# A change to a kernel

A Trainium2 kernel in raw Bass. Each change is traced through the code before it is run; then its result is given, and at the end why.

## The inputs

From the reference program:

~~~python
kernel_name = 'mk_gnn_resnorm_d2_gnn_r16_c739b2'
~~~

The reference program's inputs, by name, type and shape:

~~~text
x: float32 [6250, 256]
src: int32 [100000]
dst: int32 [100000]
edge_attr_64: float32 [100000, 64]
L0_gnn_W1: float32 [320, 256]
L0_gnn_b1: float32 [256]
L0_gnn_W2: float32 [256, 256]
L0_gnn_b2: float32 [256]
L0_gnn_Wg: float32 [320, 256]
L0_gnn_bg: float32 [256]
L0_gnn_gamma: float32 [256]
L0_gnn_beta: float32 [256]
L1_gnn_W: float32 [256, 256]
L1_gnn_b: float32 [256]
~~~

## The kernel

This version passes the check below. Parts that the changes do not touch are left out, as marked.

~~~python
import itertools
import math
from contextlib import ExitStack
import numpy as np
import concourse.bass as bass
import concourse.mybir as mybir
P = 128
GROUP = 512
TILES = 4
STEP = 2 * TILES
HOP_SLOTS = 4
HOT_TURNS = 4
# ... lines 13 to 44 left out
def wait_count(engine, semaphore, count):
    if not isinstance(count, int) or count > 0:
        engine.wait_ge(semaphore, count)
class Dense:
    def __init__(self, nodes, edges, blocks):
# ... lines 50 to 57 left out
        self.first, self.last, self.start, self.tile_start = [], [], [0], [0]
        for k in range(SEGMENTS):
            self.first.append(0 if k == 0 else min(u for u, (n, many, _) in enumerate(self.units)
                                                   if self.upper[n + many] >= self.span * k))
            self.last.append(max(u for u, (n, _, _) in enumerate(self.units) if self.lower[n] < self.span * (k + 1)))
# ... lines 63 to 134 left out
def gnn_kernel(nc, x, src, dst, edge_attr, W1, b1, W2, b2, Wg, bg, gamma, beta, Wl, bl, out):
    N, H = x.shape
    E, DE = edge_attr.shape
    KC = H // P
    H2 = 2 * H
# ... lines 140 to 144 left out
    NB = -(-N // P)
# ... lines 146 to 149 left out
    assert KC * P == H and 2 * DE == P and NG % HOP_SLOTS == 0 and R <= P and OVERLAP < GROUP
    assert H2 == 512 and HR > 2 and NC * CHUNK == NB and NB <= P and TAIL % 2 == 0
# ... lines 152 to 166 left out
    p_table = nc.dram_tensor("p_table", (N, H2), F32, kind="Internal").ap()
    hop_table = [nc.dram_tensor(f"hop_table{k}", (N, H2), F16, kind="Internal").ap() for k in range(2)]
    x3_saved = nc.dram_tensor("x3_saved", (NB * P, H), F32, kind="Internal").ap()
    w_l_saved = nc.dram_tensor("w_l_saved", (P, KC * H), F32, kind="Internal").ap()
    counts_saved = nc.dram_tensor("counts_saved", (NM - BLOCKS, P, NB, P), F16, kind="Internal").ap()
    with ExitStack() as ctx:
        def sb(name, shape, dt=F32):
            return ctx.enter_context(nc.sbuf_tensor(name, shape, dt))
        def sem(name):
            return ctx.enter_context(nc.semaphore(name))
        banks = ctx.enter_context(nc.psum_tensor("banks", [P, 8, 512], F32))
        ARENA = 127296
        arena_at = (nc.sbuf_base + 31) // 32 * 32
        sb("arena", [P, (arena_at - nc.sbuf_base + ARENA) // 4 + 1])
        def at(name, offset, shape, dt=F32):
            return nc.alloc_sbuf_tensor_at(name, shape, dt, offset=arena_at + offset).ap()
        x3_room = at("x3_room", 0, [P, NB * H])
        EDGE_AT = 50176
        w_e_hi = at("w_e_hi", EDGE_AT, [P, H2], F32R)
        w_e_lo = at("w_e_lo", EDGE_AT + 2048, [P, H2], F32R)
        w_2_hi = at("w_2_hi", EDGE_AT + 4096, [P, KC, H], F32R)
        w_2_lo = at("w_2_lo", EDGE_AT + 6144, [P, KC, H], F32R)
        bias_in = at("bias_in", EDGE_AT + 8192, [P, H2])
        bias_core = at("bias_core", 111232, [P, H])
# ... lines 191 to 197 stand in the diff
                                for name, places in (("hidden_hi", HIDDEN_HI_AT), ("hidden_lo", HIDDEN_LO_AT)))
        room = at("room", 83456, [P, STEP * HP])
        msg_lo = at("msg_lo", 83456, [P, STEP, H], F32R)
        msg_hi = at("msg_hi", 91712, [P, STEP, HP], F32R)
        p_t = at("p_t", 91712, [P, P_SLOTS, H2])
        wide_i = at("wide_i", 91712, [P, NB * WIDEST], I32)
        ROW = 4 * ND
        def scratch(name, k, dt=F32):
            return at(name, 75264 + k * ROW if k < 3 else 99904 + (k - 3) * ROW, [P, ND], dt)
        src_i, low_i, high_i = (scratch(n, k, I32) for k, n in enumerate(("src_i", "low_i", "high_i")))
        dst_c, high_c, min_c, span_c, dense_a = (scratch(n, k + 3) for k, n in enumerate(
            ("dst_c", "high_c", "min_c", "span_c", "dense_a")))
        dense_b, dense_v, dense_n = (scratch(n, k) for k, n in enumerate(("dense_b", "dense_v", "dense_n")))
        assert 75264 + 3 * ROW <= 83456 and 91712 + 4 * NB * WIDEST <= 99904
        parts = at("parts", 0, [P, NB, H2], F16)
        counts = at("counts", EDGE_AT, [P, NB, PITCH], F16)
        ring = at("ring", EDGE_AT, [P, RING, NB, P], F16)
        LAST_AT, LAST_CODES = EDGE_AT + RING * NB * P * 2, 104608
        x3_rows = at("x3_rows", LAST_AT, [P, 2, CHUNK, H])
        x3_late = at("x3_late", 0, [P, CHUNK, H])
        h_turned_sb = at("h_turned_sb", LAST_AT + 14336, [P, 2, KC, P])
        w_l_turned = at("w_l_turned", LAST_CODES, [P, KC, H])
# ... lines 220 to 224 left out
        (last_scale, last_mean, last_less, last_shift, less_top, sums, lse) = (
            at(n, 115072 + 224 * k, [P, NB]) for k, n in enumerate(
                ("last_scale", "last_mean", "last_less", "last_shift", "less_top", "sums", "lse")))
        NODE_AT, CODES_AT, CODE_ROOM = 102016, 102784, 1824
        assert 91712 + STEP * HP * 4 <= 99968 and NODE_AT + 608 + 8 * CHUNK <= CODES_AT and KC == 2
        assert EDGE_AT + NB * PITCH * 2 <= NODE_AT and LAST_AT + 16384 <= CODES_AT + 1568
        codes_at = [CODES_AT + CODE_ROOM * n for n in range(CODES)]
        codes = [at(f"codes{n}", where, [P, NB * WIDEST], F16) for n, where in enumerate(codes_at)]
        low_hot = [at(f"low_hot{n}", where + 1568, [P, P], F16) for n, where in enumerate(codes_at)]
# ... lines 234 to 289 left out
        agg = sb("agg", [P, NB + 1, HP])
        dinv = sb("dinv", [P, NB])
        dinv_square = sb("dinv_square", [P, NB])
        eps = sb("eps", [P, 1])
        gathered = sb("gathered", [P, 2, TILES, H2])
        start_room = gathered[:, :, :, :].rearrange("p s j n -> p (s j n)")
        w_e = start_room[:, 0:H2]
        w_l = start_room[:, H2:H2 + KC * H].rearrange("p (k n) -> p k n", k=KC)
        w_2 = start_room[:, 2 * H2:3 * H2].rearrange("p (k n) -> p k n", k=KC)
        w_l_store = start_room[:, 3 * H2:3 * H2 + KC * H]
        hop_rows = start_room.bitcast(F16).rearrange("p (s j n) -> p s j n", s=HOP_SLOTS, j=TILES)
        NODE_PIECES, OWN_ROWS = 6 * CHUNK + 27, 3
        NODE_END = NODE_PIECES * NC + 2 * OWN_ROWS
        stats = at("stats", NODE_AT, [P, 2, CHUNK, 6])
        moments = at("moments", NODE_AT + 352, [P, 2, CHUNK, 2])
        squares = at("squares", NODE_AT + 480, [P, 2, CHUNK])
        guess = at("guess", NODE_AT + 544, [P, 2, CHUNK])
        term = at("term", NODE_AT + 608, [P, 2, CHUNK])
        deviation = at("deviation", 106880, [P, 2, 2, CHUNK])
        shift = at("shift", 106880 + 128, [P, 2, CHUNK])
        w_x = room[:, 0:KC * H2].rearrange("p (k n) -> p k n", k=KC)
        msg = room[:, 0:STEP * H].rearrange("p (u n) -> p u n", u=STEP)
# ... lines 312 to 318 stand in the diff
        node_work node_rows node_scaled counts_cleared w_l_stored final_loaded
        slow_begun part_free
        codes_ready column_cleared built strip_ready evac_done column_added
        far_signed far_free far_ready far_spread far_hot far_gathered far_copied
        h_turned h_ready logits_done logit_rows logit_top expd y_added y_stats y_moments lse_ready
        y_deviation y_shift y_ready_act y_ready_dve""".split()
        S = {n: sem(n) for n in names}
        for c in range(NC):
            S[f"x_loaded{c}"] = sem(f"x_loaded{c}")
            S[f"x3_moved{c}"] = sem(f"x3_moved{c}")
            S[f"scaled{c}"] = sem(f"scaled{c}")
        for k in range(2):
            for n in ("hot_ready scattered agg_added slow_hot slow_scattered slow_added multiplied dense_half "
                      "dense_added part_upper part_ready").split():
                S[f"h{k}_{n}"] = sem(f"h{k}_{n}")
            for n in ("p_gathered", "ea_loaded", "hop_stored", "y_stored"):
                S[f"{n}{k}"] = sem(f"{n}{k}")
            for n in range(HOP_SLOTS):
                S[f"h{k}_gathered{n}"] = sem(f"h{k}_gathered{n}")
        for j in range(BLOCKS):
            S[f"counts_kept{j}"] = sem(f"counts_kept{j}")
        for j in range(RING):
# ... lines 341 to 343 left out
        EARLY_LOADS, BIAS_LOADS, SETUP_LOADS, FINAL_LOADS = 2, 2, 9, 2
        FIRST_TILES, PREPARED_FROM = 2, 2
        TABLES_AT = 8
        DENSE_AT, BASES_AT, W_AT = TABLES_AT + 3, TABLES_AT + 4, TABLES_AT + 5
# ... lines 348 to 444 left out
        def dense_until(c):
            return max([i + 1 for i, m in enumerate(late_blocks) if m // CHUNK == c], default=0)
# ... lines 447 to 516 left out
        def in_blocks_of(e, first, width):
            rows = counts[:, :, ds(first, width)]
            return rows if len(plan.banks_of(e)) == 1 else rows.rearrange("p b (h w) -> p b h w", h=2)
        def added(e):
            return min(e, SHARED)
        @block.sync
        def _(sp):
            def load_rows(to, of):
                sp.dma_start(to, of).then_inc(S["rows_loaded"], 16)
            def load_x(c):
                for rows, parts_of, tiles in chunk_pieces(c):
                    sp.dma_start(agg[parts_of, tiles, 0:H], by_block(x, rows)).then_inc(S[f"x_loaded{c}"], 16)
            sp.dma_start(agg[:, 0:FIRST_TILES, 0:H], by_block(x, slice(0, P * FIRST_TILES))).then_inc(S["x_loaded0"], 16)
            sp.dma_start(agg[:, FIRST_TILES:CHUNK, 0:H], by_block(x, slice(P * FIRST_TILES, P * CHUNK))).then_inc(
                S["x_loaded0"], 16)
            pairs = 2 * GROUP
            main, full = EDGE_ROWS * pairs, (R - 1) * pairs
            for rows, index in ((dst_rows, dst), (src_rows, src)):
                load_rows(rows[0:EDGE_ROWS, :, :], index[0:main].rearrange("(r s e) -> r s e", s=2, e=GROUP))
                load_rows(rows[EDGE_ROWS:R - 1, :, :], index[main:full].rearrange("(r s e) -> r s e", s=2, e=GROUP))
                load_rows(rows[R - 1:R, 0, :], index[full:full + GROUP].rearrange("(r e) -> r e", r=1))
                load_rows(rows[R - 1:R, 1, :], index[E - GROUP:E].rearrange("(r e) -> r e", r=1))
            for c in range(1, NC - 1):
# ... lines 540 to 546 stand in the diff
            def load_rows_again(c):
                for rows, parts_of, tiles in chunk_pieces(c):
                    sp.dma_start(x3[parts_of, tiles, :], by_block(x, rows)).then_inc(S[f"x3_moved{c}"], 16)
            def load_ea(i, s):
                g = 2 * i + s
                wait_count(sp, S["ea_turned"], g - 1)
                if isinstance(g, int):
                    e0 = min(GROUP * g, E - GROUP)
                    rows = edge_attr[e0:e0 + GROUP, :]
                else:
                    rows = edge_attr[ds(GROUP * g, GROUP), :]
                sp.dma_start(ea[:, s, :, :], rows.rearrange("(p j) d -> p j d", j=TILES)).then_inc(
                    S[f"ea_loaded{s}"], 16)
            def store_parts(c):
                sp.wait_ge(S["h0_part_ready"], CHUNK * (c + 1))
                for rows, parts_of, tiles in chunk_pieces(c):
                    sp.dma_start(by_block(hop_table[0], rows), parts[parts_of, tiles, :]).then_inc(S["hop_stored0"], 16)
            def store_turned(piece):
                sp.wait_ge(S["h1_part_ready"], turned_until(piece))
                for rows, parts_of, tiles in turned_pieces(piece):
                    sp.dma_start(by_block(hop_table[1], rows), parts[parts_of, tiles, :]).then_inc(S["hop_stored1"], 16)
            def keep_x3(c):
# ... lines 569 to 651 left out
                        load_x3(q)
                    loaded = 2
            for j in range(RING):
                sp.wait_ge(S[f"counts_back{j}"], 16 * len(range(j, KEPT_BLOCKS, RING)))
            for q in range(loaded, NC):
                load_x3(q)
            for s in range(2):
                sp.wait_ge(S[f"y_stored{s}"], 16 * sum(chunk_copies(LAST[q]) for q in range(s, NC, 2)))
        @block.gpsimd
        def _(pool):
            nc.gpsimd.memset(agg[:, NB - 1, :], 0.0).then_inc(S["agg_cleared"], 1)
            nc.gpsimd.memset(ident[:, :], 0.0).then_inc(S["iota_made"], 1)
            nc.gpsimd.iota(iota_i, pattern=[[1, P]], base=0, channel_multiplier=0).then_inc(S["iota_made"], 1)
            nc.gpsimd.iota(block_i, pattern=[[-P, NB]], base=0, channel_multiplier=0).then_inc(S["iota_made"], 1)
            nc.gpsimd.iota(place_i[:, :], pattern=[[1, 1]], base=0, channel_multiplier=1).then_inc(S["iota_made"], 1)
            nc.gpsimd.iota(wide_i, pattern=[[1, NB * WIDEST]], base=0, channel_multiplier=0).then_inc(
                S["iota_made"], 1)
            pool.wait_ge(S["iota_made"], 5)
            nc.gpsimd.affine_select(out=ident[:, :], in_=ident[:, :], compare_op=ALU.not_equal, fill=1.0, base=0,
                                    pattern=[[-1, P]], channel_multiplier=1).then_inc(S["consts_ready"], 1)
            nc.gpsimd.memset(ones[:, :], 1.0).then_inc(S["consts_ready"], 1)
            nc.gpsimd.memset(eps[:, :], EPS).then_inc(S["consts_ready"], 1)
# ... lines 674 to 679 stand in the diff
                    rows = index_rows[0:R, table, 1, :]
# ... lines 681 to 686 stand in the diff
                    wait_count(pool, S[semaphore], each * (n - slots + 1))
                for j in range(TILES):
                    c = TILES * g + j
                    pool.indirect_dma_start(
                        out=rows[:, n % slots, j, :], out_offset=None, in_=table[:, :],
                        in_offset=bass.IndirectOffsetOnAxis(ap=src_t[:, c:c + 1], axis=0),
                    ).then_inc(S[f"{done}{n % slots}"], 16)
            def add_beta(t):
                if t % CHUNK == 0:
                    pool.wait_ge(S[f"x3_moved{t // CHUNK}"], 16 * chunk_copies(t // CHUNK))
# ... lines 697 to 703 stand in the diff
            for g in range(NG):
                gather(p_table, gathered, 2, 0, "p_gathered", (("hidden_product", KC), ("gate_seeded", 2)), g)
                if g in beta_at:
                    add_beta(beta_at.index(g))
            pool.wait_ge(S["hop_stored0"], 16 * all_copies)
            for g in range(DENSE, NG):
                gather(hop_table[0], hop_rows, HOP_SLOTS, DENSE, "h0_gathered", (("h0_scattered", 1),), g)
            pool.wait_ge(S["hop_stored1"], 16 * all_turned)
            for g in range(DENSE, NG):
                gather(hop_table[1], hop_rows, HOP_SLOTS, DENSE, "h1_gathered", (("h1_scattered", 1),), g)
        @block.tensor
        def _(pe):
            pe.wait_ge(S["consts_ready"], 2)
            def turn_x(t):
                if t < CHUNK:
                    if t in (0, FIRST_TILES):
                        pe.wait_ge(S["x_loaded0"], 16 * 2)
                elif t % CHUNK == 0:
# ... lines 722 to 728 stand in the diff
                last.then_inc(S["xa_turned"], 1)
# ... lines 730 to 738 stand in the diff
                    pe.wait_ge(S["rows_made"], 1)
                    if OVERLAP:
                        pe.wait_ge(S["pool_masked"], 2)
                wait_count(pe, S["tables_copied"], table)
                for s in range(2):
                    for j in range(TILES):
                        last = nc.tensor.transpose(banks[:, 6 + s, j * R:(j + 1) * R],
                                                   index_rows[0:R, table, s, j:GROUP:TILES], ident[0:R, 0:R])
                last.then_inc(S["tables_turned"], 1)
            def turn_dense():
                pe.wait_ge(S["tables_copied"], 3)
                for bank, table in ((6, 0), (7, 2)):
                    for n in range(STEP):
                        last = nc.tensor.transpose(
                            banks[:, bank, n * DR:(n + 1) * DR],
                            index_rows[0:DR, table, n // TILES, n % TILES * P:(n % TILES + 1) * P], ident[0:DR, 0:DR])
                last.then_inc(S["dense_turned"], 1)
            def spread_bases():
                pe.wait_ge(S["base_spread"], 1)
                nc.tensor.matmul(banks[:, 4, 0:2 * R], ones[0:R, :], base_rows[0:R, :, :].rearrange("p s r -> p (s r)"),
                                 start=True, stop=True)
                nc.tensor.transpose(banks[0:1, 4, 2 * P:2 * P + R], span_max[0:R, :], ident[0:R, 0:R]).then_inc(
                    S["base_turned"], 1)
                pe.wait_ge(S["min_spread"], 1)
                pe.wait_ge(S["dense_copied"], 1)
                for bank, rows in ((6, min_rows), (7, span_rows)):
                    last = nc.tensor.matmul(banks[:, bank, 0:ND], ones[0:DR, :],
                                            rows[0:DR, :, :].rearrange("p j r -> p (j r)"), start=True, stop=True)
                last.then_inc(S["min_turned"], 1)
            def turn_w():
                pe.wait_ge(S["setup_loaded"], 16 * SETUP_LOADS)
                for o in range(KC):
                    for k in range(KC):
                        at = (k * KC + o) * P
# ... lines 773 to 779 stand in the diff
                    turn_table(t - TABLES_AT)
                if t == DENSE_AT:
                    turn_dense()
                if t == BASES_AT:
# ... lines 784 to 797 stand in the diff
            def turn_ea(turn, s, g):
                pe.wait_ge(S[f"ea_loaded{s}"], 16 * (turn + 1))
                wait_count(pe, S["ea_ready"], g)
                for j in range(TILES // 2):
                    last = nc.tensor.transpose(banks[:, 7, j * P:(j + 1) * P],
                                               ea[:, s, 2 * j:2 * j + 2, :].rearrange("p b d -> p (b d)"), ident[:, :])
                last.then_inc(S["ea_turned"], 1)
            def hidden_product(turn, s, g):
                pe.wait_ge(S["ea_ready"], g + 1)
                pe.wait_ge(S[f"p_gathered{s}"], 16 * TILES * (turn + 1))
                for k in range(KC):
                    columns = slice(k * P, (k + 1) * P)
                    wait_count(pe, S["hidden_ready"], 2 * g + k - 1)
                    nc.tensor.matmul(banks[:, k, :], w_e_hi[:, columns], ea_turned_sb[:, s, :], start=True, stop=False)
                    nc.tensor.matmul(banks[:, k, :], w_e_lo[:, columns], ea_turned_sb[:, s, :], start=False, stop=False)
                    for j in range(TILES):
                        last = nc.tensor.matmul(banks[:, k, turned_at(j)], gathered[:, s, j, columns], ident[:, :],
                                                start=False, stop=j == TILES - 1, is_transpose=True)
                    last.then_inc(S["hidden_product"], 1)
            def gate_product(turn, s, g):
                for half in range(2):
                    pe.wait_ge(S["gate_seeded"], 2 * g + half + 1)
                    for j in range(2 * half, 2 * half + 2):
                        to, lhs = banks[:, 2 + half, j % 2 * H:(j % 2 + 1) * H], ea_turned_sb[:, s, turned_at(j)]
                        nc.tensor.matmul(to, lhs, w_e_hi[:, H:H2], start=False, stop=False, skip_group_check=True)
                        last = nc.tensor.matmul(to, lhs, w_e_lo[:, H:H2], start=False, stop=True, skip_group_check=True)
                    last.then_inc(S["gate_product"], 1)
            def core_product(turn, s, g):
                pe.wait_ge(S["hidden_ready"], KC * (g + 1))
                for half in range(2):
                    pe.wait_ge(S["core_seeded"], 2 * g + half + 1)
                    for j in range(2 * half, 2 * half + 2):
                        products = [(a[s][k][:, turned_at(j)], b[:, k, :]) for k in range(KC)
                                    for a, b in ((hidden_hi, w_2_hi), (hidden_hi, w_2_lo), (hidden_lo, w_2_hi))]
                        for n, (lhs, rhs) in enumerate(products):
                            last = nc.tensor.matmul(banks[:, 4 + half, j % 2 * H:(j % 2 + 1) * H], lhs, rhs,
                                                    start=False, stop=n == len(products) - 1, skip_group_check=True)
# ... lines 835 to 876 left out
            def build(e):
                of = plan.banks_of(e)
                wait_count(pe, S["evac_done"], plan.last_in_banks(e) + 1)
                for a in tile_entries[e]:
# ... lines 881 to 885 left out
                    for n, bank in enumerate(of):
# ... lines 887 to 893 left out
            with pe.If(in_order):
                edge_steps(scatter, False)
                pe.wait_ge(S["hidden_ready"], KC * NG)
# ... lines 897 to 901 left out
            def multiply(m, b):
# ... lines 903 to 909 left out
                last = nc.tensor.matmul(banks[:, 4 + m % 2, 0:H2], counts[:, b, P * (m % BLOCKS):P * (m % BLOCKS + 1)],
# ... lines 911 to 915 left out
            def multiply_late(step):
# ... lines 917 to 933 left out
                last = nc.tensor.matmul(banks[:, late_bank(i), 0:H2], pairs_of, parts[:, b, :], start=place_in == 0,
# ... lines 935 to 954 left out
            def turn_h(n):
# ... lines 956 to 960 left out
                for k in range(KC):
# ... lines 962 to 964 left out
            def logits(n):
# ... lines 966 to 969 left out
                for k in range(KC):
                    last = nc.tensor.matmul(banks[:, logit_bank(n), 0:H], h_turned_sb[:, n % 2, k, :],
                                            w_l_turned[:, k, :], start=k == 0, stop=k == KC - 1)
# ... lines 973 to 1004 left out
            def gather_far(k, g):
                for j in range(TILES):
# ... lines 1007 to 1010 left out
                    def add_block(b, first, final):
                        pe.wait_ge(S["far_hot"], NB * n + b + 1)
                        for at_part in range(2):
                            rows = block_of(parts, b, H2)[:, H * at_part:H * (at_part + 1)]
# ... lines 1015 to 1022 left out
            def scatter_everywhere(k, g, spread_by, rows_of):
                pe.sem_inc(S["slow_begun"], 1)
                with pe.Fori(0, NB) as w:
                    pe.wait_ge(S[f"h{k}_slow_hot"], g * NB + w + 1)
                    for j in range(TILES):
                        of = rows_of(j)
                        for n, rows in enumerate(of):
# ... lines 1030 to 1061 left out
                    hop(k)
                with pe.Else():
                    hop_anywhere(k)
            for half in range(2 * SPARSE, last_half):
                last_stage(half)
        @block.scalar
        def _(act):
            def load(to, of, done):
                act.dma_start(to, of).then_inc(S[done], 16)
            for n, w in enumerate((W1, Wg)):
                cols = slice(n * H, (n + 1) * H)
                load(w_x[:, :, cols], w[0:H, :].rearrange("(k p) n -> p k n", p=P), "wx_loaded")
            load(bias_in[:, 0:H], b1.partition_broadcast(P), "bias_loaded")
            load(bias_in[:, H:H2], bg.partition_broadcast(P), "bias_loaded")
            for n, w in enumerate((W1, Wg)):
                cols = slice(n * H, (n + 1) * H)
                load(w_e[0:DE, cols], w[H:H + DE, :], "setup_loaded")
                load(w_e[DE:P, cols], w[H:H + DE, :], "setup_loaded")
            load(w_2, W2.rearrange("(k p) n -> p k n", p=P), "setup_loaded")
            load(w_l[:, :, :], Wl.rearrange("(k p) n -> p k n", p=P), "setup_loaded")
            load(bias_core, b2.partition_broadcast(P), "setup_loaded")
            for to, of in ((gamma_all, gamma), (beta_all, beta)):
# ... lines 1084 to 1092 stand in the diff
                act.dma_start(p_table[P * t:P * t + count, :], p_t[0:count, t % P_SLOTS, :]).then_inc(
                    S[f"p_stored{t % P_SLOTS}"], 16)
            def copy_table(n):
                act.wait_ge(S["tables_turned"], n + 1)
                by_tile = (src_t, lo_t, dst_t)[n][:, :].rearrange("p (i s j) -> p i s j", s=2, j=TILES)
                for s in range(2):
                    last = nc.scalar.copy(by_tile[:, :, s, :],
                                          banks[:, 6 + s, 0:TILES * R].rearrange("p (j i) -> p i j", j=TILES))
                last.then_inc(S["tables_copied"], 1)
            def by_edge(bank):
                return banks[:, bank, 0:ND].rearrange("p (j r) -> p r j", j=STEP)
            def in_order_of_edges(table):
                return table.rearrange("p (r j) -> p r j", j=STEP)
            def copy_dense():
                act.wait_ge(S["dense_turned"], 1)
                nc.scalar.copy(in_order_of_edges(dst_c), by_edge(7))
                nc.scalar.copy(in_order_of_edges(src_i), by_edge(6)).then_inc(S["dense_copied"], 1)
            def copy_minima():
                act.wait_ge(S["min_turned"], 1)
                nc.scalar.copy(in_order_of_edges(min_c), by_edge(6))
                nc.scalar.copy(in_order_of_edges(span_c[0:1, :]), by_edge(7)[0:1, :, :]).then_inc(S["dense_copied"], 1)
            def copy_w():
                act.wait_ge(S["w_turned"], 1)
                nc.scalar.copy(w_l_store, banks[:, 5, :]).then_inc(S["weights_copied"], 1)
            def upper_weights():
# ... lines 1118 to 1123 stand in the diff
                if t == TABLES_AT - 1:
                    upper_weights()
                if TABLES_AT <= t < TABLES_AT + 3:
                    copy_table(t - TABLES_AT)
                if t == DENSE_AT:
                    copy_dense()
                if t == BASES_AT:
                    copy_minima()
                if t == W_AT:
                    copy_w()
                if t >= 2:
                    store_p(t - 2)
            def upper_ea(turn, s, g):
                act.wait_ge(S["ea_turned"], g + 1)
                wait_count(act, S["gate_product"], 2 * (g - 1))
                for rows, columns, _ in raw_halves:
                    nc.scalar.copy(ea_turned_sb[rows, s, columns], banks[rows, 7, 0:2 * P]).then_inc(S["ea_upper"], 1)
            def upper_hidden(k):
                def stage(turn, s, g):
                    if k == 0:
                        wait_count(act, S["core_done"], 2 * (g - 1))
                    act.wait_ge(S["hidden_product"], 2 * g + k + 1)
                    nc.scalar.activation(hidden_hi[s][k], banks[:, k, :], ACT.Relu).then_inc(S["hidden_upper"], 1)
                return stage
            def upper_msg(half):
                def stage(turn, s, g):
                    act.wait_ge(S["msg_ready"], 2 * g + half + 1)
                    nc.scalar.copy(msg_of(msg_hi, s, half), msg_of(msg, s, half)).then_inc(S["msg_upper"], 1)
                return stage
            def seed_core(half):
                def stage(turn, s, g):
                    wait_count(act, S["msg_ready"], 2 * g + half - 1)
                    nc.scalar.copy(banks[:, 4 + half, :].rearrange("p (j n) -> p j n", j=2),
# ... lines 1157 to 1165 left out
            def seed_gate(turn, s, g):
                act.wait_ge(S[f"p_gathered{s}"], 16 * TILES * (turn + 1))
                for half in range(2):
                    wait_count(act, S["gate_ready"], 2 * g + half - 1)
                    nc.scalar.copy(banks[:, 2 + half, :].rearrange("p (j n) -> p j n", j=2),
                                   gathered[:, s, 2 * half:2 * half + 2, H:H2]).then_inc(S["gate_seeded"], 1)
# ... lines 1172 to 1231 left out
            def evacuate(e):
# ... lines 1233 to 1237 left out
                if shared:
                    wait_count(act, S["column_added"], e - STRIPS + 1)
                    nc.scalar.copy(strips[:, e % STRIPS, :], banks[:, plan.banks_of(e)[0], 0:NB]).then_inc(
# ... lines 1241 to 1250 left out
                nc.scalar.copy(in_blocks_of(e, coming.pop(0) + shared, width - shared), product_of(e, int(shared))).then_inc(
                    S["evac_done"], 1)
            def copy_h(n):
                act.wait_ge(S["h_turned"], n + 1)
                wait_count(act, S["logits_done"], n - 1)
                nc.scalar.copy(h_turned_sb[:, n % 2, :, :].rearrange("p k n -> p (k n)"),
# ... lines 1257 to 1296 left out
            act.wait_ge(S["banks_opened"], 1)
# ... lines 1298 to 1319 left out
        def _(dve):
# ... lines 1321 to 1332 left out
            def index_tables():
# ... lines 1334 to 1345 left out
                nc.vector.tensor_tensor(tile_span[0:R, :], tile_top[0:R, :], tile_min[0:R, :], ALU.subtract)
# ... lines 1347 to 1350 left out
                then(nc.vector.tensor_tensor(span_f[0:R, :], top_f[0:R, :], base_f[0:R, :], ALU.subtract))
# ... lines 1352 to 1364 left out
            def bias_p(t):
                dve.wait_ge(S["p_product"], t + 1)
                wait_count(dve, S[f"p_stored{t % P_SLOTS}"], 16 * (t // P_SLOTS))
                nc.vector.tensor_tensor(p_t[:, t % P_SLOTS, :], banks[:, 2 + t % 2, :], bias_in[:, :],
                                        ALU.add).then_inc(S["p_ready"], 1)
# ... lines 1370 to 1391 left out
            def code_segment(k):
# ... lines 1393 to 1397 left out
                for e, end, firsts in plan.pieces(k):
                    nc.vector.tensor_scalar(code_base[:, e:end], min_c[:, firsts], start, 0.0, ALU.subtract, ALU.max)
# ... lines 1400 to 1402 left out
                then(nc.vector.tensor_tensor(code, dst_c[:, tiles], base, ALU.subtract))
# ... lines 1404 to 1428 left out
            def check_positions():
                dve.wait_ge(S["dense_copied"], 2)
                then(nc.vector.memset(bad, 0.0))
                for lag, op in ((-SLACK, ALU.is_lt), (SLACK, ALU.is_gt)):
# ... lines 1433 to 1439 left out
                    if lag < 0:
                        then(nc.vector.tensor_tensor(expected, least, some, ALU.subtract))
                yield
            def check_spans():
                then(nc.vector.tensor_tensor(some, least, spans, ALU.add))
                for first, end, many, width in plan.runs:
                    of = tile_no[:, 0:(end - first) // many]
                    then(nc.vector.tensor_tensor(of, some[:, first + many - 1:end:many], least[:, first:end:many], ALU.subtract))
# ... lines 1448 to 1454 left out
                then(nc.vector.tensor_tensor(tile_no[:, before], some[:, before], least[:, after], ALU.subtract))
                accuse(CARRY_FROM - 2, ND - 2, tile_no[:, before], 0.0, ALU.is_ge)
                yield
                then(nc.vector.tensor_tensor(some[:, 0:ND - 1], some[:, 0:ND - 1], least[:, 1:ND], ALU.subtract))
                accuse(0, ND - 1, some[:, 0:ND - 1], 0.0, ALU.is_gt)
                yield
            def check_steps():
                for first, end, many, width in plan.runs:
                    count = (end - first) // many - (end == ND)
                    of = some[:, 0:count]
                    then(nc.vector.tensor_tensor(of, least[:, first + many:first + many * count + 1:many],
                                                 least[:, first:first + many * count:many], ALU.subtract))
# ... lines 1467 to 1470 left out
                then(nc.vector.tensor_tensor(some[:, 0:ND - RUN], least[:, RUN:ND], least[:, 0:ND - RUN], ALU.subtract))
                accuse(0, ND - RUN, some[:, 0:ND - RUN], 0.0, ALU.is_le)
                yield
            def decide():
# ... lines 1475 to 1481 left out
                for k in range(SEGMENTS):
                    for e, end, firsts in plan.pieces(k):
                        nc.vector.tensor_scalar(some[:, e:end], expected[:, firsts], plan.span * float(k), 0.0, ALU.subtract,
# ... lines 1485 to 1491 left out
            def split_rows():
                dve.wait_ge(S["base_turned"], 1)
                nc.vector.tensor_copy(base_i, banks[:, 4, 0:2 * R].rearrange("p (s r) -> p s r", s=2))
                then(nc.vector.tensor_reduce(widest, banks[0:1, 4, 2 * P:2 * P + R], AX.X, ALU.max))
                for c in range(NC - 1):
                    later = banks[0:1, 4, 0:2 * R].rearrange("p (s r) -> p s r", s=2)[:, :, complete[c] // 2:R]
                    then(nc.vector.tensor_reduce(least_base, later, AX.X, ALU.min))
                    then(nc.vector.tensor_single_scalar(too_low[:, 2 * c:2 * c + 2], least_base,
                                                        float(P * CHUNK * (c + 1)), ALU.is_lt))
                    if c in (1, 4):
                        yield
                nc.vector.tensor_single_scalar(base_row[:, :, :], base_i[0:1, :, :], P.bit_length() - 1,
                                               ALU.arith_shift_right)
                then(nc.vector.tensor_single_scalar(base_lo_i, base_i, P - 1, ALU.bitwise_and))
                then(nc.vector.tensor_copy(base_lo, base_lo_i))
                yield
                by_pair = base_lo.rearrange("p s r -> p r s")
                nc.vector.tensor_single_scalar(first_row[:, :].rearrange("p (r s) -> p r s", s=2), by_pair, place[:, 0:1],
                                               ALU.is_le)
                then(nc.vector.tensor_single_scalar(next_row[:, :].rearrange("p (r s) -> p r s", s=2), by_pair,
                                                    place[:, 0:1], ALU.is_gt))
                nc.vector.tensor_single_scalar(first_of_hop[:, :], first_row[:, DENSE:NG], 1.0 / UPPER, ALU.mult)
# ... lines 1514 to 1524 stand in the diff
            def preparation():
                yield from index_tables()
                yield from lower_weights()
                while tile_now[0] <= DENSE_AT:
                    yield
                yield from split_sources()
                while tile_now[0] <= BASES_AT:
                    yield
                yield from split_rows()
                yield from check_positions()
                yield from check_spans()
                yield from check_steps()
                yield from prepare_codes()
                for k in range(SEGMENTS):
                    yield from code_segment(k)
# ... lines 1540 to 1545 stand in the diff
                tile_now[0] = t
                if t >= PREPARED_FROM:
                    next(prepared, None)
                bias_p(t)
            for _ in prepared:
                pass
            for s in range(P_SLOTS):
                dve.wait_ge(S[f"p_stored{s}"], 16 * -(-(NB - s) // P_SLOTS))
            dve.wait_ge(S["p_product"], NB)
            dve.wait_ge(S["agg_cleared"], 4)
            nc.vector.tensor_copy(msg_hi[:, :, H:HP], ones[:, 0:2 * STEP].rearrange("p (u n) -> p u n", u=STEP))
            def lower_ea(turn, s, g):
                for half, (rows, columns, others) in enumerate(raw_halves):
                    dve.wait_ge(S["ea_upper"], 2 * g + half + 1)
                    last = nc.vector.tensor_tensor(ea_turned_sb[others, s, columns], banks[rows, 7, 0:2 * P],
                                                   ea_turned_sb[rows, s, columns].bitcast(F32), ALU.subtract)
                last.then_inc(S["ea_ready"], 1)
            def lower_hidden(k):
                def stage(turn, s, g):
                    dve.wait_ge(S["hidden_upper"], 2 * g + k + 1)
                    nc.vector.scalar_tensor_tensor(out=hidden_lo[s][k], in0=banks[:, k, :], scalar=0.0,
                                                   in1=hidden_hi[s][k].bitcast(F32), op0=ALU.max,
                                                   op1=ALU.subtract).then_inc(S["hidden_ready"], 1)
# ... lines 1569 to 1578 left out
            def lower_msg(half):
                def stage(turn, s, g):
                    dve.wait_ge(S["msg_upper"], 2 * g + half + 1)
                    nc.vector.tensor_tensor(msg_of(msg_lo, s, half), msg_of(msg, s, half),
                                            msg_of(msg_hi, s, half).bitcast(F32),
                                            ALU.subtract).then_inc(S[f"msg_split{half}"], 1)
# ... lines 1585 to 1608 left out
            def add_anywhere(turn, s, g):
                with dve.Fori(0, NB) as w:
                    dve.wait_ge(S["slow_added"], g * NB + w + 1)
                    for j in range(TILES):
                        last = nc.vector.tensor_scalar(hot[:, TILES * s + j, :], iota[:, :], column(dst_t, TILES * g + j),
                                                       column(block_starts, w), ALU.subtract, ALU.is_equal)
# ... lines 1615 to 1650 left out
            def node_piece(c, q):
# ... lines 1652 to 1672 left out
                if n == 0:
                    rows = agg[:, L * c + j, 0:H]
                    return nc.vector.scalar_tensor_tensor(out=rows, in0=rows, scalar=moments[:, 0, j, 0:1], in1=gamma_all,
                                                          op0=ALU.subtract, op1=ALU.mult)
# ... lines 1677 to 1711 left out
            def lower_rows(k, uppers, tiles):
                dve.wait_ge(S[f"h{k}_part_upper"], uppers)
                nc.vector.scalar_tensor_tensor(out=parts[:, tiles, H:H2], in0=agg[:, tiles, 0:H], scalar=UPPER,
                                               in1=parts[:, tiles, 0:H], op0=ALU.mult, op1=ALU.subtract).then_inc(
# ... lines 1716 to 1850 left out
            def finish(q):
                of, rows = slice(CHUNK * q, CHUNK * (q + 1)), last_rows(q)
                dve.wait_ge(S["lse_ready"], q + 1)
                then(nc.vector.tensor_tensor(last_less[:, of], less_top[:, of], lse[:, of], ALU.subtract))
                then(nc.vector.tensor_tensor(last_mean[:, of], last_moments[:, of, 0], last_less[:, of], ALU.add))
                nc.vector.tensor_tensor(last_less[:, of], last_less[:, of], last_mean[:, of], ALU.subtract)
# ... lines 1857 to 1959 left out
            def add_everywhere(k, g, spread_by, scale):
                hop_of = f"h{k}_"
                dve.sem_inc(S["slow_begun"], 1)
                with dve.Fori(0, NB) as w:
                    dve.wait_ge(S[hop_of + "slow_added"], g * NB + w + 1)
                    for j in range(TILES):
                        last = nc.vector.tensor_scalar(spread_by[:, j, :], iota[:, :], column(dst_t, TILES * g + j),
                                                       column(block_starts, w), ALU.subtract, ALU.is_equal)
# ... lines 1968 to 2043 left out
~~~

## The check

Each version is built for the chip and then run in the instruction-level simulator with its race detector on. The run must end, and the outputs must be finite and agree with the reference within bounds. A version can fail by a data race, a semaphore race, a deadlock, NaN or inf, wrong values, a read of memory that it has not written, or a refusal by the build. The simulator fills memory that was never written with NaN and refuses most reads of bytes that still belong to an earlier tile.

## Change 1, to the kernel above

~~~diff
--- before.py
+++ after.py
@@ -191,7 +191,12 @@
         ea = at("ea", EDGE_AT + 12288, [P, 2, TILES, DE])
         ea_turned_sb = at("ea_turned_sb", EDGE_AT + 14336, [P, 2, GROUP], F32R)
         gate = [at("gate0", EDGE_AT + 18432, [P, TILES, H]), at("gate1", 107136, [P, TILES, H])]
-        x_turned_sb = at("x_turned_sb", EDGE_AT + 22528, [P, 2, KC, P])
+        X_SLOTS = 3
+        x_hi = at("x_hi", EDGE_AT + 18432, [P, X_SLOTS, KC, P], F32R)
+        x_lo = at("x_lo", EDGE_AT + 14336, [P, X_SLOTS, KC, P], F32R)
+        x_raw = at("x_raw", EDGE_AT + 21504, [P, X_SLOTS, KC * P])
+        w_x_hi = at("w_x_hi", 83456 + 4096, [P, KC, H2], F32R)
+        w_x_lo = at("w_x_lo", 83456, [P, KC, H2], F32R)
         HIDDEN_HI_AT = ((75264, 77312), (EDGE_AT + 22528, EDGE_AT + 8192))
         HIDDEN_LO_AT = ((79360, 81408), (EDGE_AT + 10240, 99968))
         hidden_hi, hidden_lo = ([[at(f"{name}{s}{k}", places[s][k], [P, GROUP], F32R) for k in range(KC)] for s in range(2)]
@@ -312,7 +317,7 @@
         names = """rows_loaded bias_loaded wx_loaded setup_loaded consts_ready iota_made agg_cleared rows_made tables_turned
         tables_copied w_turned weights_copied w_split base_spread base_turned fits_known pool_masked self_dve
         dense_turned dense_copied min_spread min_turned beta_added
-        xa_turned xa_ready p_product p_ready banks_opened
+        xa_turned xa_upper xa_ready p_product p_ready banks_opened
         ea_turned ea_upper ea_ready hidden_product hidden_upper hidden_ready
         gate_product gate_seeded gate_ready core_seeded core_done msg_ready msg_upper msg_split0 msg_split1 hot_ready scattered agg_added
         slow_hot slow_scattered slow_added
@@ -540,7 +545,7 @@
                 load_x(c)
             sp.wait_ge(S["agg_cleared"], 1)
             load_x(NC - 1)
-            sp.wait_ge(S["weights_copied"], 3)
+            sp.wait_ge(S["weights_copied"], 4)
             sp.dma_start(w_l_saved, w_l_store).then_inc(S["w_l_stored"], 16)
             sp.wait_ge(S["fits_known"], 1)
             sp.wait_ge(S["agg_cleared"], 2)
@@ -674,6 +679,13 @@
             nc.gpsimd.memset(x3[:, NB - 1, :], 0.0).then_inc(S["agg_cleared"], 1)
             nc.gpsimd.memset(agg[:, NB, :], 0.0).then_inc(S["agg_cleared"], 1)
             nc.gpsimd.memset(agg[:, 0:NB - 1, H:HP], 0.0).then_inc(S["agg_cleared"], 1)
+            def lower_x(t):
+                pool.wait_ge(S["xa_upper"], t + 1)
+                nc.gpsimd.tensor_tensor(x_lo[:, t % X_SLOTS, :, :].rearrange("p k n -> p (k n)"), x_raw[:, t % X_SLOTS, :],
+                                        x_hi[:, t % X_SLOTS, :, :].rearrange("p k n -> p (k n)").bitcast(F32),
+                                        ALU.subtract).then_inc(S["xa_ready"], 1)
+            for t in range(TABLES_AT):
+                lower_x(t)
             pool.wait_ge(S["rows_made"], 1)
             if OVERLAP:
                 for table in (1, 2):
@@ -681,6 +693,8 @@
                     nc.gpsimd.affine_select(
                         out=rows, in_=rows, compare_op=ALU.is_ge, fill=-1.0, base=(R - 1) * 2 * GROUP - OVERLAP,
                         pattern=[[1, GROUP]], channel_multiplier=-2 * GROUP).then_inc(S["pool_masked"], 1)
+            for t in range(TABLES_AT, NB):
+                lower_x(t)
             def gather(table, rows, slots, first, done, free, g):
                 n = g - first
                 for semaphore, each in free:
@@ -697,7 +711,7 @@
                 nc.gpsimd.tensor_tensor(x3[:, t, :], x3[:, t, :], beta_all, ALU.add).then_inc(S["beta_added"], 1)
             pool.wait_ge(S["setup_loaded"], 16 * SETUP_LOADS)
             pool.wait_ge(S["tables_copied"], 1)
-            pool.wait_ge(S["w_split"], 2)
+            pool.wait_ge(S["w_split"], 3)
             pool.wait_ge(S["w_l_stored"], 16)
             for n in range(P_SLOTS):
                 pool.wait_ge(S[f"p_stored{n}"], 16 * -(-(NB - n) // P_SLOTS))
@@ -722,7 +736,7 @@
                     pe.wait_ge(S[f"x_loaded{t // CHUNK}"], 16 * chunk_copies(t // CHUNK))
                     if t // CHUNK == NC - 1:
                         pe.wait_ge(S["agg_cleared"], 1)
-                wait_count(pe, S["xa_ready"], t - 1)
+                wait_count(pe, S["xa_upper"], t - 1)
                 for k in range(KC):
                     last = nc.tensor.transpose(banks[:, t % 2, k * P:(k + 1) * P],
                                                agg[:, t, k * P:(k + 1) * P], ident[:, :])
@@ -730,9 +744,12 @@
             def product_x(t):
                 pe.wait_ge(S["xa_ready"], t + 1)
                 wait_count(pe, S["p_ready"], t - 1)
-                for k in range(KC):
-                    last = nc.tensor.matmul(banks[:, 2 + t % 2, :], x_turned_sb[:, t % 2, k, :], w_x[:, k, :],
-                                            start=k == 0, stop=k == KC - 1)
+                if t == 0:
+                    pe.wait_ge(S["w_split"], 1)
+                products = [(a[:, t % X_SLOTS, k, :], b[:, k, :]) for k in range(KC)
+                            for a, b in ((x_hi, w_x_hi), (x_hi, w_x_lo), (x_lo, w_x_hi))]
+                for n, (lhs, rhs) in enumerate(products):
+                    last = nc.tensor.matmul(banks[:, 2 + t % 2, :], lhs, rhs, start=n == 0, stop=n == len(products) - 1)
                 last.then_inc(S["p_product"], 1)
             def turn_table(table):
                 if table == 0:
@@ -773,7 +790,7 @@
                         last = nc.tensor.transpose(banks[:, 5, at:at + P], w_l[:, o, k * P:(k + 1) * P], ident[:, :])
                 last.then_inc(S["w_turned"], 1)
             pe.wait_ge(S["wx_loaded"], 16 * EARLY_LOADS)
-            for t in range(NB + 1):
+            for t in range(NB + 2):
                 if t < NB:
                     turn_x(t)
                 if TABLES_AT <= t < TABLES_AT + 3:
@@ -784,14 +801,14 @@
                     spread_bases()
                 if t == W_AT:
                     turn_w()
-                if t >= 1:
-                    product_x(t - 1)
+                if t >= 2:
+                    product_x(t - 2)
             pe.wait_ge(S["p_ready"], NB)
-            pe.wait_ge(S["weights_copied"], 3)
+            pe.wait_ge(S["weights_copied"], 4)
             pe.wait_ge(S["tables_copied"], 3)
             pe.wait_ge(S["dense_copied"], 2)
             pe.wait_ge(S["fits_known"], 1)
-            pe.wait_ge(S["w_split"], 2)
+            pe.wait_ge(S["w_split"], 3)
             for bank in range(2, 6):
                 last = nc.tensor.matmul(banks[:, bank, :], w_e_hi[:, 0:P], w_e_hi[:, :], start=True, stop=True)
             last.then_inc(S["banks_opened"], 1)
@@ -1084,9 +1101,9 @@
                 load(to, of.partition_broadcast(P), "setup_loaded")
             def copy_x(t):
                 act.wait_ge(S["xa_turned"], t + 1)
-                wait_count(act, S["p_product"], t - 1)
-                nc.scalar.copy(x_turned_sb[:, t % 2, :, :].rearrange("p k n -> p (k n)"),
-                               banks[:, t % 2, 0:H]).then_inc(S["xa_ready"], 1)
+                wait_count(act, S["p_product"], t - X_SLOTS + 1)
+                nc.scalar.copy(x_hi[:, t % X_SLOTS, :, :].rearrange("p k n -> p (k n)"), banks[:, t % 2, 0:H])
+                nc.scalar.copy(x_raw[:, t % X_SLOTS, :], banks[:, t % 2, 0:H]).then_inc(S["xa_upper"], 1)
             def store_p(t):
                 act.wait_ge(S["p_ready"], t + 1)
                 count = P if t < NB - 1 else TAIL
@@ -1118,6 +1135,8 @@
                 act.wait_ge(S["setup_loaded"], 16 * SETUP_LOADS)
                 nc.scalar.copy(w_e_hi[:, :], w_e[:, :]).then_inc(S["weights_copied"], 1)
                 nc.scalar.copy(w_2_hi[:, :, :], w_2).then_inc(S["weights_copied"], 1)
+            act.wait_ge(S["wx_loaded"], 16 * EARLY_LOADS)
+            nc.scalar.copy(w_x_hi[:, :, :], w_x).then_inc(S["weights_copied"], 1)
             for t in range(NB + 2):
                 if t < NB:
                     copy_x(t)
@@ -1514,11 +1533,11 @@
                 nc.vector.tensor_single_scalar(next_of_hop[:, :], next_row[:, DENSE:NG], 1.0 / UPPER, ALU.mult)
                 yield
             def lower_weights():
-                dve.wait_ge(S["weights_copied"], 1)
+                dve.wait_ge(S["weights_copied"], 2)
                 nc.vector.tensor_tensor(w_e_lo[:, :], w_e[:, :], w_e_hi[:, :].bitcast(F32), ALU.subtract).then_inc(
                     S["w_split"], 1)
                 yield
-                dve.wait_ge(S["weights_copied"], 2)
+                dve.wait_ge(S["weights_copied"], 3)
                 nc.vector.tensor_tensor(w_2_lo[:, :, :], w_2, w_2_hi[:, :, :].bitcast(F32), ALU.subtract).then_inc(
                     S["w_split"], 1)
                 yield
@@ -1540,6 +1559,8 @@
                 yield from finish_codes()
                 yield from mark_covered()
                 yield from decide()
+            dve.wait_ge(S["weights_copied"], 1)
+            nc.vector.tensor_tensor(w_x_lo[:, :, :], w_x, w_x_hi[:, :, :].bitcast(F32), ALU.subtract).then_inc(S["w_split"], 1)
             dve.wait_ge(S["bias_loaded"], 16 * BIAS_LOADS)
             prepared, tile_now = preparation(), [0]
             for t in range(NB):
~~~

### Trace

1. The diff, hunk by hunk.
- Layout: `x_turned_sb` goes. New are `x_hi`, `x_lo`, `x_raw` (three slots each), `w_x_hi` and `w_x_lo`.
- Names: `xa_upper`.
- SP: `weights_copied` 3 becomes 4.
- Pool: `lower_x(t)` for t 0..7 before the masks, 8..NB-1 after. `w_split` 2 becomes 3.
- PE: `turn_x` waits on `xa_upper`. `product_x` makes six matmuls into bank 2 + t%2. The loop runs to NB+2 with a lag of two. End counts become 4 and 3.
- ACT: `copy_x` makes two copies. One copy of `w_x` precedes the loop.
- DVE: `w_x_lo` is made first. `lower_weights` counts rise by one.

2. Bytes. H2 = 512 gives H = 256 and KC = 2. `x3_room` ends at 50176 = NB*1024, which suggests NB = 49. One x slot is 2*128*4 = 1024 bytes, so three take 3072. Relative to `EDGE_AT`, `x_lo` is 14336..17408, `x_hi` 18432..21504 and `x_raw` 21504..24576. They are disjoint. They cover `ea_turned_sb` (14336..18432), `gate0` (18432..22528) and `hidden_hi[1][0]` (22528..24576), which belong to the edge phase. `ea` ends at 14336 and is not touched, so an early edge load does no harm. 50176+24576 = 74752 lies below 75264, where the scratch rows begin.

3. Weights. `w_x` is 4096 bytes at 83456..87552, and `w_x_lo` has exactly the same bytes. `w_x_hi` is 87552..91648, below `p_t` and `wide_i` at 91712. Does `w_x_lo` destroy `w_x` too early? The subtract reads and writes each element at the same address, in the same shape and order. The Trainium skill warns of partial overlap in the two-port modes, but this overlap is exact and `tensor_tensor` has no two-port mode. ACT's read of `w_x` precedes it through `dve.wait_ge(S["weights_copied"], 1)`, and the loads precede ACT's copy through `act.wait_ge(S["wx_loaded"], 16 * EARLY_LOADS)`, two loads. PE no longer reads `w_x`. Whether lines 234 to 289 put set-up scratch on these ranges cannot be seen.

4. Who writes the new operands before PE reads them? `w_x_hi` is written by ACT, with `weights_copied` = 1. `w_x_lo` is written by DVE after that, with `w_split` = 1, and PE waits for that at t == 0. `x_hi` is written by ACT, whose `xa_upper` Pool waits for. `x_lo` is written by Pool, whose `xa_ready` PE waits for. Every chain has a line.

5. The first ACT copy, into `x_hi`, carries no increment; the second does. Both are on one engine whose queue the Trainium skill gives as strict FIFO, one instruction after the other. The second copy has the same length and its increment fires on its own completion. The skill warns about same-engine visibility for a direct successor, while this reader is a further engine behind a semaphore. `copy_dense` also increments only after the second of two copies. No concrete failure follows from the printed lines.

6. Slot reuse. `copy_x(t)` waits `p_product` >= t-2. For t = 0, 1, 2 the count is not positive and is skipped, and these use slots 0, 1, 2. At t = 3, slot 0, the count is 1: `product_x(0)` is complete, so `x_hi` slot 0 is free of PE. That product waited for `xa_ready` >= 1, so `lower_x(0)` has read `x_raw` and `x_hi`. `lower_x(3)` overwrites `x_lo` slot 0 only after `xa_upper` >= 4, behind the same wait. At t = 48, slot 0, the count is 46, meaning `product_x(45)`, also slot 0. Reuse is ordered.

7. PSUM. `turn_x(t)` writes bank t%2 after `xa_upper` >= t-1, which means both ACT reads of tile t-2 are done. Pool reads only SBUF, as it must. `product_x(t)` writes bank 2+t%2 after `p_ready` >= t-1, so `bias_p(t-2)` has read it. The group starts at n == 0 and stops at n == 5. Each output is 512 fp32, one bank.

8. Steady-state cycle? PE at t = 20: `turn_x(20)` needs `copy_x(18)`, which needs `p_product` 16, given at PE t = 17. `product_x(18)` needs `lower_x(18)`, from `copy_x(18)`, and `p_ready` 17 from `bias_p(16)`. ACT at t = 20 reaches `store_p(18)` after `copy_x(20)` and waits for `p_ready` 19, from PE t = 20. No ring closes. At the end, t = 49 and 50 run `product_x(47)` and `product_x(48)`, so `p_product` reaches NB.

9. Does Pool's split at `TABLES_AT` hang? PE at t = 8 waits in `turn_table(0)` for `rows_made` and `pool_masked`. Pool masks after `lower_x(7)`, which needs `copy_x(7)`: `xa_turned` 8 from PE t = 7, and `p_product` >= 5 from PE t = 6. ACT reaches t = 7 after `store_p(4)`, which needs `bias_p(4)`. PE has made products 0..5 by then, so that can proceed. From t = 8, `product_x(6)` needs only `lower_x(6)`. At t = 10 `product_x(8)` needs `lower_x(8)`, after the masks, which is ordered.

10. The lag leaves DVE one product less at PE t = 8: it can finish `bias_p(5)` and call `next(prepared)` for t = 2..6, five pieces, formerly six. `rows_made` must fall in those, and a DVE wait on `pool_masked` must not come before `bias_p(4)`. The yields of `index_tables` are left out. One bound is visible: `lower_weights` waits for ACT's t = 7 work, behind `bias_p(4)`, so in the passing code `index_tables` already spans at least t = 2, 3, 4. The first `lower_weights` piece at t = 5 or later needs `copy_x(7)`, `p_product` 5, and is reachable. The name `rows_made` belongs to the rows that later steps use, so an early piece is likely, though not shown.

11. Bases. PE at t = 12 waits for `base_spread` and `min_spread` with products to 9 made, so DVE has pieces to t = 10, nine in all. `split_sources` starts only past `DENSE_AT`, so those two come from earlier pieces, probably in time. `copy_dense` at ACT t = 11 needs `p_product` 9, given at PE t = 10, so `dense_copied` 1 arrives.

12. Counts. `weights_copied` is now `w_x`, `w_e`, `w_2`, `w_l` in ACT order: 1, 2, 3, 4. `lower_weights` waits 2 and 3, and SP and PE wait 4. `w_split` is 1, 2, 3 from DVE alone. `xa_ready` comes from Pool alone. No wait can be met by a foreign increment.

13. Handover. The edge phase starts on PE after `p_ready` >= NB, behind every product and every `lower_x`. ACT waits for `banks_opened`, and DVE waits for `p_product` NB before `msg_hi`. The old x and weight bytes are finished with.

14. Operands. fp32r matmuls with 128 columns stationary and 512 moving have the form of `w_e_hi`. Pool's subtract takes two fp32 SBUF inputs, each core on its own partitions. Values: hi*hi + hi*lo + lo*hi drops only lo*lo.

15. Weighing: no certain fault. The riskiest new access is Pool's write of `x_lo` over a slot that PE read, closed by `wait_count(act, S["p_product"], t - X_SLOTS + 1)`. What remains is a hang in unseen DVE pieces, or unseen scratch on the new ranges. The forecast is a pass.

Verdict before the run: it passes the check (chance of passing: 71 in 100).

### Result

The version passed the check. It also gave the right result on a Trainium2 chip.

## Why change 1 passed

A near version was refused by the build:

~~~text
ValueError: I-898 (InstTensorTensor): ins[0], tensor 'banks', is in PSUM, which the Pool engine (nc.gpsimd) cannot read or write, and the compiler refuses it. Issue this instruction on nc.vector or nc.scalar, or give it a tensor in SBUF
  line 2061, in kernel: gnn_kernel(nc, *args, out)
  line 664, in gnn_kernel: @block.gpsimd
  line 687, in _: lower_x(t)
  line 683, in lower_x: nc.gpsimd.tensor_tensor(x_lo[:, t % X_SLOTS, :, :].rearrange("p k n -> p (k n)"), banks[:, t % 2, 0:H],
~~~

From that version to this one:

~~~diff
--- before.py
+++ after.py
@@ -195,4 +195,5 @@
         x_hi = at("x_hi", EDGE_AT + 18432, [P, X_SLOTS, KC, P], F32R)
         x_lo = at("x_lo", EDGE_AT + 14336, [P, X_SLOTS, KC, P], F32R)
+        x_raw = at("x_raw", EDGE_AT + 21504, [P, X_SLOTS, KC * P])
         w_x_hi = at("w_x_hi", 83456 + 4096, [P, KC, H2], F32R)
         w_x_lo = at("w_x_lo", 83456, [P, KC, H2], F32R)
@@ -681,5 +682,5 @@
             def lower_x(t):
                 pool.wait_ge(S["xa_upper"], t + 1)
-                nc.gpsimd.tensor_tensor(x_lo[:, t % X_SLOTS, :, :].rearrange("p k n -> p (k n)"), banks[:, t % 2, 0:H],
+                nc.gpsimd.tensor_tensor(x_lo[:, t % X_SLOTS, :, :].rearrange("p k n -> p (k n)"), x_raw[:, t % X_SLOTS, :],
                                         x_hi[:, t % X_SLOTS, :, :].rearrange("p k n -> p (k n)").bitcast(F32),
                                         ALU.subtract).then_inc(S["xa_ready"], 1)
@@ -736,5 +737,5 @@
                     if t // CHUNK == NC - 1:
                         pe.wait_ge(S["agg_cleared"], 1)
-                wait_count(pe, S["xa_ready"], t - 1)
+                wait_count(pe, S["xa_upper"], t - 1)
                 for k in range(KC):
                     last = nc.tensor.transpose(banks[:, t % 2, k * P:(k + 1) * P],
@@ -1102,6 +1103,6 @@
                 act.wait_ge(S["xa_turned"], t + 1)
                 wait_count(act, S["p_product"], t - X_SLOTS + 1)
-                nc.scalar.copy(x_hi[:, t % X_SLOTS, :, :].rearrange("p k n -> p (k n)"),
-                               banks[:, t % 2, 0:H]).then_inc(S["xa_upper"], 1)
+                nc.scalar.copy(x_hi[:, t % X_SLOTS, :, :].rearrange("p k n -> p (k n)"), banks[:, t % 2, 0:H])
+                nc.scalar.copy(x_raw[:, t % X_SLOTS, :], banks[:, t % 2, 0:H]).then_inc(S["xa_upper"], 1)
             def store_p(t):
                 act.wait_ge(S["p_ready"], t + 1)
~~~

The riskiest choice is giving the new subtraction to Pool. The value it needs, the transposed tile, first exists only in PSUM, in `banks[:, t % 2, 0:H]`. The near version passed that operand directly to `nc.gpsimd.tensor_tensor`, and the build refused it: `ins[0], tensor 'banks', is in PSUM, which the Pool engine (nc.gpsimd) cannot read or write`. The deciding rule stands in that message, and the Trainium skill's PSUM page states the same.

In this version ACT makes two SBUF copies, `x_hi` and `x_raw`, and Pool subtracts `x_hi` from `x_raw[:, t % X_SLOTS, :]`, so all three Pool operands are in SBUF. The increment of `xa_upper` is on the second copy, and Pool waits for `t + 1` before reading. ScalarE's queue is strict FIFO by the skill.

Because Pool no longer reads the bank, PE may reuse it once both ACT reads are done: `wait_count(pe, S["xa_upper"], t - 1)`. The near version still held the bank until `xa_ready`.

The three SBUF slots stay safe through `wait_count(act, S["p_product"], t - X_SLOTS + 1)`. At t = 3 it asks for 1, so product 0, and before it Pool's subtraction of tile 0, has finished with slot 0. A version without this wait was not run.

The trace in hindsight. The forecast was right. Step 7 decided it with Pool reading only SBUF, and step 6 closed slot reuse.

Step 2 is false: "They cover `ea_turned_sb` (14336..18432)". `x_lo` ends at 17408 and `x_hi` begins at 18432, so only 14336..17408 is covered.

Step 9 is false: "`product_x(6)` needs only `lower_x(6)`". It also waits for `p_ready` 5.

Steps 3, 9, 10 and 11 leaned on left-out lines, for set-up scratch and for the DVE pieces; step 10's early `rows_made` was a guess. The pass settles that these cause no failure in the simulator, and the chip gave the right result too.

To carry over. When a change moves arithmetic on a matmul or transpose result to Pool, check that every Pool operand is an SBUF copy, and that the bank and the copy's slots are each released by a wait on their last reader.
